# Completion semaphores for the conditioning-vector and bias loads, and the waits on them in the GpSimd and Vector programs

A Trainium2 kernel in raw Bass, reviewed for correctness before it was run.

## The reference

~~~python
import numpy as np
import jax
import jax.numpy as jnp
def _softmax(x, axis=-1):
    return jax.nn.softmax(x, axis=axis)
def _gelu(x):
    return jax.nn.gelu(x, approximate=True)
def _silu(x):
    return jax.nn.silu(x)
def _sigmoid(x):
    return jax.nn.sigmoid(x)
def _layernorm(x, axis=-1, eps=1e-05):
    m = jnp.mean(x, axis=axis, keepdims=True)
    v = jnp.var(x, axis=axis, keepdims=True)
    return (x - m) / jnp.sqrt(v + eps)
def _scatter_add(tgt, idx, src, axis=0):
    return tgt.at[idx].add(src)
def _segment_sum(src, seg, n):
    return jax.ops.segment_sum(src, seg, n)
kernel_name = 'mk_cond_resid_d1_seqx_r2_4806c4'
def setup_inputs(seed: int=0):
    np.random.seed(seed)
    _w = jnp.asarray
    def _rec_inputs():
        import jax
        import jax.numpy as jnp
        _rk = jax.random.key(seed)
        x = 0.000341 + 1 * jax.random.normal(jax.random.fold_in(_rk, 1), (4, 1024, 512), jnp.float32)
        _lenS = 1024 - jax.random.randint(jax.random.fold_in(_rk, 7), (4,), 0, max(1, 1024 // 4) + 1, jnp.int32)
        _lenS2 = 1024 - jax.random.randint(jax.random.fold_in(_rk, 8), (4,), 0, max(1, 1024 // 4) + 1, jnp.int32)
        cond_512 = -0.003599 + 1.01223 * jax.random.normal(jax.random.fold_in(_rk, 11), (4, 256), jnp.float32)
        return (x, cond_512)
    x, cond_512 = _rec_inputs()
    def _L0_cond_setup():
        import jax, jax.numpy as jnp
        import numpy as np
        B, L, D = (8, 1024, 512)
        key = jax.random.key(seed)
        k0, k1, k2, k3 = jax.random.split(key, 4)
        hidden0 = jax.random.normal(k0, (B, D // 2), dtype=jnp.float32)
        hidden1 = jax.random.normal(k1, (B, D // 2), dtype=jnp.float32)
        x = jax.random.normal(k2, (B, L, D), dtype=jnp.float32)
        W = jax.random.normal(k3, (3 * D, D), dtype=jnp.float32) * (1.0 / np.sqrt(3 * D))
        b = jnp.zeros((D,), dtype=jnp.float32)
        return {'hidden0': hidden0, 'hidden1': hidden1, 'x': x, 'W': W, 'b': b}
    _L0_cond_all = _L0_cond_setup()
    _L0_cond_in = {k: v for k, v in _L0_cond_all.items() if k in ('W', 'b')}
    del _L0_cond_all
    return {'x': x, 'cond_512': cond_512, 'L0_cond_W': _L0_cond_in['W'], 'L0_cond_b': _L0_cond_in['b']}
def reference(x, cond_512, L0_cond_W, L0_cond_b):
    import jax
    import jax.numpy as jnp
    def _L0_cond_ref(hidden0, hidden1, x, W, b):
        import jax, jax.numpy as jnp
        import numpy as np
        B, L, D = (8, 1024, 512)
        hidden = jnp.concatenate([hidden0, hidden1], axis=-1)
        x_mean = jnp.mean(x, axis=1, keepdims=True)
        ones_L = jnp.ones((1, L, 1), dtype=x.dtype)
        fused = jnp.concatenate([x, x_mean * ones_L, hidden[:, None, :] * ones_L], axis=-1)
        relation = jax.nn.relu(jnp.einsum('bld,do->blo', fused, W) + b)
        return relation
    x = x + _L0_cond_ref(cond_512, cond_512, x, L0_cond_W, L0_cond_b)
    return x
_drawn_inputs = setup_inputs
def setup_inputs(seed=0):
    import zlib
    import numpy as np
    out = dict(_drawn_inputs(seed))
    spreads = {'L0_cond_b': (0.0, 0.1)}
    factors = {}
    for name, (base, spread) in spreads.items():
        noise = np.random.default_rng([zlib.crc32(name.encode()), seed]).standard_normal(out[name].shape)
        drawn = base * np.exp(spread * noise) if base else spread * noise
        out[name] = jnp.asarray(drawn.astype(out[name].dtype))
    for name, factor in factors.items():
        out[name] = (out[name] * factor).astype(out[name].dtype)
    return out
~~~

## The kernel before

This version passed the check below.

~~~python
from contextlib import ExitStack
import concourse.bass as bass
from concourse import mybir
F32 = mybir.dt.float32
F32R = mybir.dt.float32r
BF16 = mybir.dt.bfloat16
ALU = mybir.AluOpType
ACT = mybir.ActivationFunctionType
P = 128
Q = 32
NQ = P // Q
NL = 512
HL = NL // 2
LB = NL // Q
XT_BANKS = 2
Y_BANKS = 4
SLOTS = 4
RELU_RING = 8
BACK_RING = 4
WARM = 14
def build(nc, x, cond, w, bvec, out):
    B, L, D = x.shape
    C = cond.shape[1]
    NK = D // P
    H = L // NL
    G = B * H
    CK = C // P
    LAST = G - 1
    assert D == NK * P and D == NQ * NK * Q and H == 2 and w.shape == (3 * D, D) and 2 * C == D
    assert NK % XT_BANKS == 0 and NK == Y_BANKS == BACK_RING and RELU_RING == H * NK
    pieces = [(0, l, HL, k) for l in (0, HL) for k in range(NK)]
    pieces += [(g, 0, NL, k) for g in range(1, G) for k in range(NK)]
    def pieces_to(g):
        return NK * g + NK * (g > 0 if isinstance(g, int) else 1)
    tiles = [(g, 0, NL, t) for g in range(LAST) for t in range(NK)]
    tiles += [(LAST, l, HL, t) for l in (0, HL) for t in range(NK)]
    def steps_of_x(n, ahead):
        return 1 if SLOTS <= tiles[n][0] + ahead < G else 0
    xv = x.rearrange("b (h lb lm) (j e) -> (b h) j lm lb e", h=H, lm=Q, j=NQ)
    ov = out.rearrange("b (h lb lm) (j e) -> (b h) j lm lb e", h=H, lm=Q, j=NQ)
    wv = w[0:2 * D, :].rearrange("(s j k m) o -> s j m k o", s=2, j=NQ, m=Q)
    w3v = w[2 * D:3 * D, :].rearrange("(r p k) o -> r p k o", r=2, k=CK)
    cv = cond.rearrange("b (p k) -> p b k", k=CK)
    def by_tile(rows):
        return rows.rearrange("p (j t m) -> p t j m", j=NQ, t=NK)
    def as_tiles(rows):
        return rows.rearrange("p t (j m) -> p t j m", j=NQ)
    with ExitStack() as ctx:
        def sb(name, shape, dt=F32):
            return ctx.enter_context(nc.sbuf_tensor(name, shape, dt))
        def psum(name, shape):
            return ctx.enter_context(nc.psum_tensor(name, shape, F32))
        def sem(name):
            return ctx.enter_context(nc.semaphore(name))
        xa = sb("xa", [P, G, LB, P])
        w1 = sb("w1", [P, NK, D])
        w2 = sb("w2", [P, NK, D])
        w3 = sb("w3", [P, 2, CK, D])
        w3sum = sb("w3sum", [P, CK, D])
        w2x = sb("w2x", [P, D])
        ones = sb("ones", [P, P])
        w1h = sb("w1h", [P, NK, NK, P], F32R)
        w1l = sb("w1l", [P, NK, NK, P], F32R)
        xh = sb("xh", [P, SLOTS, NK, NL], F32R)
        xl = sb("xl", [P, SLOTS, NK, NL], F32R)
        relu_t = sb("relu_t", [P, RELU_RING, NL])
        back = sb("back", [P, BACK_RING, LB, Q])
        cond_c = sb("cond_c", [P, B, CK])
        cond_t = sb("cond_t", [P, CK, NQ, Q])
        b_row = sb("b_row", [P, D])
        xsum = sb("xsum", [P, G + 1, NK])
        bsum = sb("bsum", [P, NK])
        const_row = sb("const_row", [P, P])
        bias_row = sb("bias_row", [P, P])
        bias = sb("bias", [P, B, NK, Q])
        warm = sb("warm", [P, NL], BF16)
        act_warm = sb("act_warm", [P, 1])
        ps_xt = psum("ps_xt", [P, XT_BANKS, NL])
        ps_y = psum("ps_y", [P, Y_BANKS, NL])
        ps_const = psum("ps_const", [P, D])
        ps_mean = psum("ps_mean", [P, D])
        x0_landed = [sem(f"x0_landed{h}") for h in range(2)]
        x_landed = [sem(f"x_landed{h}") for h in range(H)]
        w1_landed = [sem(f"w1_landed{k}") for k in range(2)]
        w1_q23_landed = [sem(f"w1_q23_landed{k}") for k in range(2)]
        w2_landed, w3_landed, small_landed = sem("w2_landed"), sem("w3_landed"), sem("small_landed")
        stored = sem("stored")
        warm_zeroed, cond_zeroed, ones_set = sem("warm_zeroed"), sem("cond_zeroed"), sem("ones_set")
        w1h_ready, w1l_ready, w3_added = sem("w1h_ready"), sem("w1l_ready"), sem("w3_added")
        cond_spread, const_summed, const_ready = sem("cond_spread"), sem("const_summed"), sem("const_ready")
        halves_summed, bsum_ready = sem("halves_summed"), sem("bsum_ready")
        w2x_step = sem("w2x_step")
        mean_done, bias_summed, bias_ready = sem("mean_done"), sem("bias_summed"), sem("bias_ready")
        xt_ready, xh_ready, xl_ready = sem("xt_ready"), sem("xh_ready"), sem("xl_ready")
        y_ready, y_saved, relu_done = sem("y_ready"), sem("y_saved"), sem("relu_done")
        turned_back, added, last_added = sem("turned_back"), sem("added"), sem("last_added")
        def load_x0(eng, half):
            lbs = slice(half * LB // 2, (half + 1) * LB // 2)
            for j in range(NQ):
                eng.dma_start(xa[Q * j:Q * j + Q, 0, lbs], xv[0, j, :, lbs]).then_inc(x0_landed[half], 16)
        def load_w1(eng, half, quadrants, landed):
            ks = slice(half * NK // 2, (half + 1) * NK // 2)
            for j in quadrants:
                eng.dma_start(w1[Q * j:Q * j + Q, ks], wv[0, j, :, ks]).then_inc(landed[half], 16)
        def store_last(eng, quadrants):
            for half in range(2):
                eng.wait_ge(last_added, NK * (half + 1))
                lbs = slice(half * LB // 2, (half + 1) * LB // 2)
                for j in quadrants:
                    eng.dma_start(ov[LAST, j, :, lbs], xa[Q * j:Q * j + Q, LAST, lbs]).then_inc(stored, 16)
        block = ctx.enter_context(nc.Block())
        @block.sync
        def _(sp):
            def load_x(g, h):
                for j in range(NQ):
                    sp.dma_start(xa[Q * j:Q * j + Q, g], xv[g, j]).then_inc(x_landed[h], 16)
            load_x0(sp, 0)
            load_w1(sp, 1, range(0, 2), w1_landed)
            load_x0(sp, 1)
            load_x(1, 1)
            sp.dma_start(cond_c[:], cv).then_inc(small_landed, 16)
            for j in range(NQ):
                sp.dma_start(w2[Q * j:Q * j + Q], wv[1, j]).then_inc(w2_landed, 16)
            for r in range(2):
                sp.dma_start(w3[:, r], w3v[r]).then_inc(w3_landed, 16)
            sp.dma_start(b_row[:], bvec.partition_broadcast(P)).then_inc(small_landed, 16)
            load_x(2, 0)
            with sp.Fori(1, B - 1) as b:
                sp.wait_ge(x_landed[1], 16 * NQ * b)
                load_x(H * b + 1, 1)
                sp.wait_ge(x_landed[0], 16 * NQ * b)
                load_x(H * b + 2, 0)
            sp.wait_ge(x_landed[1], 16 * NQ * (B - 1))
            load_x(LAST, 1)
            with sp.Fori(0, LAST) as g:
                sp.wait_ge(added, NK * g + NK)
                for j in range(NQ):
                    sp.dma_start(ov[g, j], xa[Q * j:Q * j + Q, g]).then_inc(stored, 16)
            store_last(sp, range(0, 2))
            sp.wait_ge(stored, 16 * (NQ * LAST + 2 * NQ))
        @block.gpsimd
        def _(pool):
            load_w1(pool, 0, range(2, NQ), w1_q23_landed)
            load_w1(pool, 1, range(2, NQ), w1_q23_landed)
            nc.gpsimd.memset(cond_t[:], 0.0).then_inc(cond_zeroed, 1)
            for k in range(NK):
                pool.wait_ge(w1_landed[k // 2], 16 * NQ // 2)
                pool.wait_ge(w1_q23_landed[k // 2], 16 * NQ // 2)
                pool.wait_ge(w1h_ready, k + 1)
                nc.gpsimd.tensor_tensor(as_tiles(w1l[:, k]), by_tile(w1[:, k]), as_tiles(w1h[:, k]),
                                        ALU.subtract).then_inc(w1l_ready, 1)
            def residual(g, t, n):
                pool.wait_ge(turned_back, n)
                rows = xa[:, g, :, Q * t:Q * t + Q]
                nc.gpsimd.tensor_tensor(rows, rows, back[:, t], ALU.add).then_inc(added, 1)
            pool.wait_ge(small_landed, 16 * 2)
            pool.wait_ge(cond_zeroed, 1)
            for j in range(NQ):
                nc.gpsimd.tensor_copy(cond_t[:, :, j, 0:B], cond_c[:].rearrange("p b k -> p k b")).then_inc(cond_spread, 1)
            pool.wait_ge(w3_landed, 16 * 2)
            nc.gpsimd.tensor_tensor(w3sum[:], w3[:, 0], w3[:, 1], ALU.add).then_inc(w3_added, 1)
            with pool.Fori(0, LAST) as g:
                for t in range(NK):
                    residual(g, t, NK * g + t + 1)
        @block.scalar
        def _(act):
            load_w1(act, 0, range(0, 2), w1_landed)
            act.wait_ge(ones_set, 1)
            nc.scalar.activation(act_warm[:], ones[:, 0:1], ACT.Relu)
            def w1_high(k):
                act.wait_ge(w1_landed[k // 2], 16 * NQ // 2)
                act.wait_ge(w1_q23_landed[k // 2], 16 * NQ // 2)
                nc.scalar.activation(as_tiles(w1h[:, k]), by_tile(w1[:, k]), ACT.Copy).then_inc(w1h_ready, 1)
            def x_high(n):
                g, l, nl, k = pieces[n]
                part = g + 1 if g else l // HL
                act.wait_ge(xt_ready, n + 1)
                nc.scalar.activation(xh[:, g % SLOTS, k, l:l + nl], ps_xt[:, n % XT_BANKS, 0:nl], ACT.Copy,
                                     accum_out=xsum[:, part, k:k + 1]).then_inc(xh_ready, 1)
            def save(n):
                act.wait_ge(y_ready, n + 1)
                nc.scalar.activation(relu_t[:, n % RELU_RING], ps_y[:, n], ACT.Copy).then_inc(y_saved, 1)
            def relu(n):
                g, l, nl, t = tiles[n]
                products, slot = ps_y[:, t, l:l + nl], n % RELU_RING
                if g == 0:
                    act.wait_ge(y_saved, n + 1)
                    products = relu_t[:, slot]
                else:
                    act.wait_ge(y_ready, n + 1)
                    if n >= RELU_RING:
                        act.wait_ge(turned_back, n + 1 - RELU_RING)
                if n % (H * NK) == 0 and l == 0:
                    act.wait_ge(bias_ready, g // H + 1)
                nc.scalar.activation(relu_t[:, slot, 0:nl], products, ACT.Relu,
                                     bias=bias[:, g // H, t, g // H:g // H + 1]).then_inc(relu_done, 1)
            w1_high(0)
            w1_high(1)
            x_high(0)
            x_high(1)
            for k in range(2, NK):
                w1_high(k)
                x_high(k)
            x_beside = (1, 0, 1, 1, 0, 2, 1, 1)
            n_x = pieces_to(H) + 1
            assert n_x + sum(x_beside) == pieces_to(SLOTS)
            for n in range(NK, n_x):
                if n == pieces_to(H) - 1:
                    save(0)
                if n == n_x - 1:
                    for t in range(1, NK):
                        save(t)
                x_high(n)
            for n in range(len(tiles)):
                for _n in range(x_beside[n] if n < H * NK else 0):
                    x_high(n_x)
                    n_x += 1
                relu(n)
                for _n in range(steps_of_x(n, 2)):
                    x_high(n_x)
                    n_x += 1
            store_last(act, range(2, NQ))
        @block.vector
        def _(dve):
            def turn_x(n):
                g, l, nl, k = pieces[n]
                if k == 0:
                    if g == 0:
                        dve.wait_ge(x0_landed[l // HL], 16 * NQ)
                    else:
                        dve.wait_ge(x_landed[g % H], 16 * NQ * ((g + 1) // H))
                if n >= XT_BANKS:
                    dve.wait_ge(xl_ready, n + 1 - XT_BANKS)
                nc.vector.transpose(ps_xt[:, n % XT_BANKS, 0:nl],
                                    xa[:, g, l // Q:(l + nl) // Q, Q * k:Q * k + Q]).then_inc(xt_ready, 1)
            def x_low(n):
                g, l, nl, k = pieces[n]
                dve.wait_ge(xh_ready, n + 1)
                nc.vector.tensor_tensor(xl[:, g % SLOTS, k, l:l + nl], ps_xt[:, n % XT_BANKS, 0:nl],
                                        xh[:, g % SLOTS, k, l:l + nl], ALU.subtract).then_inc(xl_ready, 1)
            def turn_back(n):
                g, l, nl, t = tiles[n]
                dve.wait_ge(relu_done, n + 1)
                if n >= BACK_RING:
                    if n < NK * LAST + BACK_RING:
                        dve.wait_ge(added, n + 1 - BACK_RING)
                    else:
                        dve.wait_ge(last_added, n + 1 - BACK_RING - NK * LAST)
                nc.vector.transpose(back[:, t, 0:nl // Q], relu_t[:, n % RELU_RING, 0:nl].rearrange("p (lb om) -> p lb om", om=Q)
                                    ).then_inc(turned_back, 1)
            def mean_terms(b):
                if b == 0:
                    nc.vector.tensor_tensor(xsum[:, 1], xsum[:, 0], xsum[:, 1], ALU.add).then_inc(halves_summed, 1)
                    dve.wait_ge(w2_landed, 16 * NQ)
                    dve.wait_ge(halves_summed, 1)
                else:
                    dve.wait_ge(mean_done, b)
                    dve.wait_ge(w2x_step, NK * b)
                nc.vector.tensor_tensor(bsum[:], xsum[:, H * b + 1], xsum[:, H * b + 2], ALU.add).then_inc(bsum_ready, 1)
                dve.wait_ge(bsum_ready, b + 1)
                nc.vector.tensor_scalar(w2x[:], w2[:, 0], bsum[:, 0:1], None, ALU.mult).then_inc(w2x_step, 1)
                for k in range(1, NK):
                    dve.wait_ge(w2x_step, NK * b + k)
                    nc.vector.scalar_tensor_tensor(out=w2x[:], in0=w2[:, k], scalar=bsum[:, k:k + 1], in1=w2x[:],
                                                   op0=ALU.mult, op1=ALU.add).then_inc(w2x_step, 1)
            def residual(n):
                g, l, nl, t = tiles[n]
                dve.wait_ge(turned_back, n + 1)
                rows = xa[:, g, l // Q:(l + nl) // Q, Q * t:Q * t + Q]
                nc.vector.tensor_tensor(rows, rows, back[:, t, 0:nl // Q], ALU.add).then_inc(last_added, 1)
            def sum_bias(b):
                dve.wait_ge(mean_done, b + 1)
                for j in range(NQ):
                    rows, cols = slice(Q * j, Q * j + Q), slice(P * j, P * j + P)
                    nc.vector.scalar_tensor_tensor(out=bias_row[rows], in0=ps_mean[rows, cols], scalar=1.0 / L, in1=const_row[rows],
                                                   op0=ALU.mult, op1=ALU.add).then_inc(bias_summed, 1)
                dve.wait_ge(bias_summed, NQ * (b + 1))
                nc.vector.transpose(bias[:, b], bias_row[:].rearrange("p (t b) -> p t b", b=Q)).then_inc(bias_ready, 1)
            def turn_and_split(first, end):
                for n in range(first, end):
                    early = n + 1 < end and pieces[n + 1][3] > 0
                    if early:
                        turn_x(n + 1)
                    x_low(n)
                    if n + 1 < end and not early:
                        turn_x(n + 1)
            nc.vector.memset(warm[:], 0.0).then_inc(warm_zeroed, 1)
            nc.vector.memset(ones[:], 1.0).then_inc(ones_set, 1)
            turn_x(0)
            turn_and_split(0, pieces_to(H))
            mean_terms(0)
            n_x = pieces_to(H)
            turn_x(n_x)
            turn_and_split(n_x, n_x + 1)
            dve.wait_ge(const_summed, 1)
            dve.wait_ge(small_landed, 16 * 2)
            for j in range(NQ):
                rows, cols = slice(Q * j, Q * j + Q), slice(P * j, P * j + P)
                nc.vector.tensor_tensor(const_row[rows], ps_const[rows, cols], b_row[rows, cols], ALU.add).then_inc(const_ready, 1)
            dve.wait_ge(const_ready, NQ)
            sum_bias(0)
            turn_x(n_x + 1)
            turn_and_split(n_x + 1, pieces_to(SLOTS))
            mean_terms(1)
            n_x = pieces_to(SLOTS)
            for n, (g, l, nl, t) in enumerate(tiles):
                if t == 0 and l == 0:
                    if g % H == H - 1 and g // H + 1 < B - 1:
                        sum_bias(g // H + 1)
                    elif g == H * (B - 1):
                        sum_bias(B - 1)
                turn_back(n)
                if g == LAST:
                    residual(n)
                for _n in range(steps_of_x(n, 3)):
                    if t == 0:
                        turn_x(n_x)
                    if t < NK - 1:
                        turn_x(n_x + 1)
                    x_low(n_x)
                    n_x += 1
                if g + SLOTS - 1 < G and g > 0 and g % H == 0 and t == NK - 1:
                    mean_terms(g // H + 1)
        @block.tensor
        def _(pe):
            pe.wait_ge(warm_zeroed, 1)
            for _n in range(WARM):
                nc.tensor.matmul(ps_mean[:], warm[:, 0:P], warm[:], start=True, stop=True)
            def mm(t, ls, lhs, rhs, start=False, stop=False):
                return nc.tensor.matmul(ps_y[:, t, ls], lhs, rhs, start=start, stop=stop, skip_group_check=True)
            def product(slot, k, t, ls=slice(0, NL)):
                mm(t, ls, w1h[:, k, t], xh[:, slot, k, ls], start=(k == 0))
                mm(t, ls, w1h[:, k, t], xl[:, slot, k, ls])
                return mm(t, ls, w1l[:, k, t], xh[:, slot, k, ls], stop=(k == NK - 1))
            def tile(g, slot, t):
                for k in range(NK):
                    if t == 0:
                        pe.wait_ge(xl_ready, pieces_to(g) + k + 1)
                    last = product(slot, k, t)
                last.then_inc(y_ready, 1)
            def mean_bias(b):
                pe.wait_ge(w2x_step, NK * b + NK)
                nc.tensor.matmul(ps_mean[:], ones[:], w2x[:], start=True, stop=True).then_inc(mean_done, 1)
            for half in range(2):
                ls = slice(half * HL, (half + 1) * HL)
                for k in range(NK):
                    pe.wait_ge(xh_ready, NK * half + k + 1)
                    if half == 0:
                        pe.wait_ge(w1h_ready, k + 1)
                    for t in range(NK):
                        mm(t, ls, w1h[:, k, t], xh[:, 0, k, ls], start=(half == 0 and k == 0))
                    pe.wait_ge(xl_ready, NK * half + k + 1)
                    for t in range(NK):
                        mm(t, ls, w1h[:, k, t], xl[:, 0, k, ls])
            for t in range(NK):
                for k in range(NK):
                    if t == 0:
                        pe.wait_ge(w1l_ready, k + 1)
                    last = mm(t, slice(0, NL), w1l[:, k, t], xh[:, 0, k], stop=(k == NK - 1))
                last.then_inc(y_ready, 1)
            for t in range(NK):
                pe.wait_ge(y_saved, t + 1)
                tile(1, 1, t)
                if t == 0:
                    pe.wait_ge(cond_spread, NQ)
                    pe.wait_ge(w3_added, 1)
                    for k in range(CK):
                        last = nc.tensor.matmul(ps_const[:], cond_t[:, k].rearrange("p j b -> p (j b)"), w3sum[:, k],
                                                start=(k == 0), stop=(k == CK - 1))
                    last.then_inc(const_summed, 1)
                    mean_bias(0)
            def even_group(b):
                for t in range(NK):
                    pe.wait_ge(relu_done, NK * (H * b - 1) + t + 1)
                    tile(H * b, (H * b) % SLOTS, t)
                    if t == 2:
                        pe.wait_ge(bias_ready, b)
                        mean_bias(b)
            with pe.Fori(1, B - 1) as b:
                even_group(b)
                for t in range(NK):
                    pe.wait_ge(relu_done, NK * H * b + t + 1)
                    tile(H * b + 1, (H * b + 1) % SLOTS, t)
            even_group(B - 1)
            for n, (g, l, nl, t) in enumerate(tiles):
                if g == LAST:
                    pe.wait_ge(relu_done, n + 1 - Y_BANKS)
                    for k in range(NK):
                        if n == NK * LAST:
                            pe.wait_ge(xl_ready, pieces_to(g) + k + 1)
                        last = product(g % SLOTS, k, t, slice(l, l + nl))
                    last.then_inc(y_ready, 1)
_INS = ['x', 'cond_512', 'L0_cond_W', 'L0_cond_b']
_OUTS = [((4, 1024, 512), 'float32')]
def kernel(**inputs):
    import numpy as _np
    import concourse.bacc as _bacc
    from concourse import mybir as _mybir
    from concourse.bass_utils import run_bass_kernel_spmd as _run
    nc = _bacc.Bacc("TRN2", target_bir_lowering=False, num_devices=1)
    arrays, args = {}, []
    for name in _INS:
        a = _np.ascontiguousarray(inputs[name])
        arrays[f"in_{name}_dram"] = a
        args.append(nc.dram_tensor(f"in_{name}_dram", a.shape, _mybir.dt.from_np(a.dtype), kind="ExternalInput").ap())
    for i, (shape, dtype) in enumerate(_OUTS):
        dt = _mybir.dt.from_np(_np.dtype(dtype))
        args.append(nc.dram_tensor(f"out_{i}_dram", shape, dt, kind="ExternalOutput").ap())
    build(nc, *args)
    r = _run(nc, [arrays], core_ids=[0])
    return r.results[0]["out_0_dram"]
~~~

## The change

The change gives each of the two small loads its own completion semaphore: `cond_landed` for the conditioning vector and `b_landed` for the bias row. GpSimd then waits only for the conditioning vector before it spreads it into `cond_t`. The Vector engine waits only for the bias row before it forms `const_row`. GpSimd no longer stalls on a bias load that the sync queue issues after `w2` and `w3`.

~~~diff
--- before.py
+++ after.py
@@ -82,9 +82,10 @@
         x0_landed = [sem(f"x0_landed{h}") for h in range(2)]
         x_landed = [sem(f"x_landed{h}") for h in range(H)]
         w1_landed = [sem(f"w1_landed{k}") for k in range(2)]
         w1_q23_landed = [sem(f"w1_q23_landed{k}") for k in range(2)]
-        w2_landed, w3_landed, small_landed = sem("w2_landed"), sem("w3_landed"), sem("small_landed")
+        w2_landed, w3_landed = sem("w2_landed"), sem("w3_landed")
+        cond_landed, b_landed = sem("cond_landed"), sem("b_landed")
         stored = sem("stored")
         warm_zeroed, cond_zeroed, ones_set = sem("warm_zeroed"), sem("cond_zeroed"), sem("ones_set")
         w1h_ready, w1l_ready, w3_added = sem("w1h_ready"), sem("w1l_ready"), sem("w3_added")
         cond_spread, const_summed, const_ready = sem("cond_spread"), sem("const_summed"), sem("const_ready")
@@ -117,14 +118,14 @@
             load_x0(sp, 0)
             load_w1(sp, 1, range(0, 2), w1_landed)
             load_x0(sp, 1)
             load_x(1, 1)
-            sp.dma_start(cond_c[:], cv).then_inc(small_landed, 16)
+            sp.dma_start(cond_c[:], cv).then_inc(cond_landed, 16)
             for j in range(NQ):
                 sp.dma_start(w2[Q * j:Q * j + Q], wv[1, j]).then_inc(w2_landed, 16)
             for r in range(2):
                 sp.dma_start(w3[:, r], w3v[r]).then_inc(w3_landed, 16)
-            sp.dma_start(b_row[:], bvec.partition_broadcast(P)).then_inc(small_landed, 16)
+            sp.dma_start(b_row[:], bvec.partition_broadcast(P)).then_inc(b_landed, 16)
             load_x(2, 0)
             with sp.Fori(1, B - 1) as b:
                 sp.wait_ge(x_landed[1], 16 * NQ * b)
                 load_x(H * b + 1, 1)
@@ -152,9 +153,9 @@
             def residual(g, t, n):
                 pool.wait_ge(turned_back, n)
                 rows = xa[:, g, :, Q * t:Q * t + Q]
                 nc.gpsimd.tensor_tensor(rows, rows, back[:, t], ALU.add).then_inc(added, 1)
-            pool.wait_ge(small_landed, 16 * 2)
+            pool.wait_ge(cond_landed, 16)
             pool.wait_ge(cond_zeroed, 1)
             for j in range(NQ):
                 nc.gpsimd.tensor_copy(cond_t[:, :, j, 0:B], cond_c[:].rearrange("p b k -> p k b")).then_inc(cond_spread, 1)
             pool.wait_ge(w3_landed, 16 * 2)
@@ -292,9 +293,9 @@
             n_x = pieces_to(H)
             turn_x(n_x)
             turn_and_split(n_x, n_x + 1)
             dve.wait_ge(const_summed, 1)
-            dve.wait_ge(small_landed, 16 * 2)
+            dve.wait_ge(b_landed, 16)
             for j in range(NQ):
                 rows, cols = slice(Q * j, Q * j + Q), slice(P * j, P * j + P)
                 nc.vector.tensor_tensor(const_row[rows], ps_const[rows, cols], b_row[rows, cols], ALU.add).then_inc(const_ready, 1)
             dve.wait_ge(const_ready, NQ)
~~~

## The check

The check is the build for the chip, then a run in the instruction-level simulator with its race detector on. The run must end, and the outputs must be finite and agree with the reference within bounds. The ways it can end:

A. it passes
B. a data race: two accesses to the same memory (SBUF, PSUM or DRAM) that nothing orders, a PSUM bank conflict among them
C. a semaphore race: a wait that different increments can meet, or an increment or clear that is not ordered with a wait and can change what the wait sees
D. deadlock or hang: instructions wait on each other for ever, whether the build finds the cycle, the simulator stops, or the run times out
E. NaN or inf turns up in an output or on the way
F. wrong values: finite, but they differ from the reference by more than the check allows
G. a read of memory that was never written or still holds another tile's data, or an access out of bounds
H. the build refuses the kernel: no space, an operand or instruction that the hardware rules do not allow, or a check of the builder such as low-precision accumulation
I. the chip stops the program with an error

## The review, before the run

**Names.** The old semaphore had five uses: its definition, two `then_inc`s on SP, one wait on GpSimd and one on Vector. All five are replaced, so no stale `small_landed` remains to fail the build. The kernel now allocates 37 semaphores instead of 36, below the 256 on the core, of which some are reserved.

**`cond_c`.**
- Its only writer is `sp.dma_start(cond_c[:], cv).then_inc(cond_landed, 16)`.
- Its only readers are the four `tensor_copy`s into `cond_t`, on GpSimd.
- `pool.wait_ge(cond_landed, 16)` stands directly before them.
- One DMA feeds the semaphore, so 16 can only mean that this load has landed in full. The Trainium skill's page "DMA: Bandwidth & Descriptors" says an intermediate value proves nothing and the full count does. No second DMA can fill in the count.

**`b_row`.**
- Its only writer is the broadcast load, which increments `b_landed` by 16.
- Its only reader is the `const_row` add on Vector, four quadrant instructions behind `dve.wait_ge(b_landed, 16)`.
- GpSimd never touches `b_row`, so it loses nothing it needed.

**Order the old joint wait gave indirectly.** The old 32 told GpSimd that the bias had landed and told Vector that `cond_c` had landed. Each later consumer was checked for reliance on that:
- `w3` is read on GpSimd behind `pool.wait_ge(w3_landed, 16 * 2)`, with two DMAs of 16.
- `w2` is read on Vector behind `w2_landed` at 64, with four DMAs of 16.
- `cond_t` is zeroed, then waited on with `cond_zeroed`, then copied into. PE waits `cond_spread` at NQ = 4, and four copies increment it.
- `w3sum` reaches PE through `w3_added` at 1.
- `ps_const` reaches Vector through `const_summed`, incremented by the last of the CK = 2 matmuls.
- `const_row` is complete at `const_ready` = 4 before `sum_bias(0)`.
- The `xa` rows that GpSimd updates are ordered through `turned_back`, `relu_done`, `y_ready` (for group 0 by way of `y_saved`), `xl_ready` and `x_landed` (for group 0 `x0_landed`). Neither small load is part of that chain.

**Deadlock.** SP issues both loads before its first wait, which is inside `Fori(1, B - 1)`. Both semaphores therefore reach 16 unconditionally. Each new wait needs a subset of what the old one needed, so no new cycle can form. Neither semaphore is incremented or waited on inside a loop, and neither is cleared.

**Earlier GpSimd timing.** GpSimd may start the `cond_t` copies earlier, while `w2`, `w3` and `b_row` are in flight. Those transfers write other tensors. `w3sum` still waits for `w3`. The copies write only columns `0:B` of four disjoint `j` slices. The `cond_t` columns that are not copied hold zero from the memset.

**PSUM.** The tensors take 2 + 4 + 1 + 1 = 8 banks. `ps_const` has its own bank, written once by PE and read once by Vector after `const_summed`. `mean_bias(0)`, which follows on PE, writes `ps_mean` in another bank. An earlier `cond_spread` cannot move the constant matmuls ahead of `tile(1, 1, 0)` in PE's order.

**Shared waits elsewhere.** The `x_landed` chain keeps one batch of four DMAs in flight per semaphore, with `wait_ge(..., 16 * NQ * b)` before the next batch. It is untouched.

**Numerics and shapes.** No operand, dtype, access pattern or arithmetic order changed. The fp32r splits, the bias sum and the residual are those of the version that passed.

**Least trusted place.** This is the Vector wait before `const_row`, since it now knows directly only about the bias. The other operand, `ps_const`, is ordered by `dve.wait_ge(const_summed, 1)` one line above. PE reaches that increment only after `cond_spread` and `w3_added`, and GpSimd reaches those only after `cond_landed` and `w3_landed`. The chain closes.

Chances: A 96%, B 1%, C 1%, D 0.5%, E 0.2%, F 0.5%, G 0.3%, H 0.4%, I 0.1%.

Forecast: A

## The result

The version passed the check.

## Why

The change moves no data and no arithmetic. It splits one completion count into two, and each consumer keeps a wait on the load it reads.

**`cond_c`.** SP writes it with `sp.dma_start(cond_c[:], cv).then_inc(cond_landed, 16)`. Only GpSimd reads it, in four `tensor_copy`s behind `pool.wait_ge(cond_landed, 16)`. One DMA feeds the semaphore, so 16 is its full count and nothing else can supply part of it. A likely slip was to keep `small_landed` and merely lower this wait to 16. Two loads in flight would then add to one count, and their partial completions could sum to 16 with neither load finished (not run).

**`b_row`.** It is written by the load that increments `b_landed`. It is read by the `const_row` adds behind `dve.wait_ge(b_landed, 16)`. Had the two names been swapped on this line, Vector would wait for the conditioning vector and read `b_row` with no direct order against its load (not run).

**The counts.** Each new semaphore rises to 16 once, outside any loop, and each wait asks for 16. Leaving `16 * 2` on either wait would ask for 32 from a semaphore that ends at 16, and that engine would wait for ever (not run).

**The other operand of `const_row`.** Vector no longer waits directly for `cond_c`, yet `ps_const` depends on it. The order survives through these lines:
- GpSimd passes `cond_landed`, and its four copies raise `cond_spread` to 4.
- PE waits `pe.wait_ge(cond_spread, NQ)` and `pe.wait_ge(w3_added, 1)` before the CK = 256 / 128 = 2 constant matmuls.
- The second of these matmuls increments `const_summed`, and Vector waits `dve.wait_ge(const_summed, 1)`.

**What the old wait gave GpSimd by accident.** SP issues the bias load after both `w3` loads, so the old wait for 32 tended to come after `w3`. It was never the guard for `w3`, because `pool.wait_ge(w3_landed, 16 * 2)` stands before the `w3sum` add and is unchanged. Without that line, the earlier start of GpSimd would expose `w3` (not run).

**No new cycle.** SP issues both small loads before its first wait, which is inside `Fori(1, B - 1)`. No wait on another engine can hold them back. Both new waits ask for a subset of what the old ones asked for.

**`cond_t`.** The memset and the copies stay ordered by `pool.wait_ge(cond_zeroed, 1)`, so an earlier `cond_c` cannot let a copy overtake the zeroing.

The version before the change passed the same check, and this one passes. That settles the check in the simulator for both. It does not show that GpSimd gained any time, since no timing is printed. Nor does it show which of the orderings above the simulated run came close to needing; the account of each rests on reading the code.

## On a chip

The pass leaves open how the two loads interleave with the neighbouring transfers on a chip, and whether the split saves any time; no run on a chip is shown. The Trainium skill's page "DMA: Bandwidth & Descriptors" supports one semaphore per load in flight, because up to 16 DMA engines finish independently and only the full count proves that the data has landed.

## The review in hindsight

The forecast was right. The deciding step was to list what the old joint wait had ordered indirectly and to find an explicit wait for each consumer: `w3_landed` for `w3`, `cond_zeroed` for `cond_t`, and the path through PE to `const_summed` for `ps_const`. The sentence "Each new wait needs a subset of what the old one needed" then closed the deadlock question, together with the note that SP issues both loads before it waits on anything.

Two phrases are loose. The review says `ps_const` is "written once by PE and read once by Vector", but two matmuls accumulate into it and four quadrant adds read it, as its own earlier bullets state. Nothing turns on this, because only the second matmul carries `then_inc(const_summed, 1)` and all four adds stand behind the wait on it. The review also says of the `xa` chain that "Neither small load is part of that chain", but the first relu waits for `bias_ready`, which follows both loads through `const_row`. Nothing turns on this either, because each of those links keeps its own wait.

The review also justified the count of 16 by the single DMA behind each semaphore. That is what separates this change from one that only lowers the number in a shared wait.

## What to carry to other kernels

When a semaphore shared by several loads is split, list everything the old wait ordered, including data that reached the waiter through another engine, and find an explicit wait for each item. Recount each new wait against the increments of its own semaphore alone. A partial count on a semaphore that several DMAs in flight together increment does not show that any particular one of them has landed; the full count on a semaphore that one load alone increments shows that this load has.
